# Output phase rework: eight input slots that also hold the sum and feed the store, two sigmoid slots, a longer unrolled period, and a re-laid arena

A Trainium2 kernel in raw Bass, reviewed for correctness before it was run.

## The reference

~~~python
import numpy as np
import jax
import jax.numpy as jnp
def _softmax(x, axis=-1):
    return jax.nn.softmax(x, axis=axis)
def _gelu(x):
    return jax.nn.gelu(x, approximate=True)
def _silu(x):
    return jax.nn.silu(x)
def _sigmoid(x):
    return jax.nn.sigmoid(x)
def _layernorm(x, axis=-1, eps=1e-05):
    m = jnp.mean(x, axis=axis, keepdims=True)
    v = jnp.var(x, axis=axis, keepdims=True)
    return (x - m) / jnp.sqrt(v + eps)
def _scatter_add(tgt, idx, src, axis=0):
    return tgt.at[idx].add(src)
def _segment_sum(src, seg, n):
    return jax.ops.segment_sum(src, seg, n)
kernel_name = 'mk_gnn_preln_d1_gnn_r32_5e6e5a'
def setup_inputs(seed: int=0):
    np.random.seed(seed)
    _w = jnp.asarray
    def _rec_inputs():
        import jax
        import jax.numpy as jnp
        _gk = jax.random.key(seed)
        x = -0.0003713 + 1 * jax.random.normal(jax.random.fold_in(_gk, 1), (50000, 256), jnp.float32)
        src = jax.random.randint(jax.random.fold_in(_gk, 2), (25000,), 0, 50000, jnp.int32)
        dst = jnp.minimum((50000 * jax.random.uniform(jax.random.fold_in(_gk, 3), (25000,)) ** 2.0).astype(jnp.int32), 49999)
        _o = jnp.argsort(dst, stable=True)
        src = src[_o]
        dst = dst[_o]
        edge_attr_256 = -6.47781e-05 + 0.999943 * jax.random.normal(jax.random.fold_in(_gk, 12), (25000, 256), jnp.float32)
        return (x, src, dst, edge_attr_256)
    x, src, dst, edge_attr_256 = _rec_inputs()
    def _L0_gnn_setup():
        import jax, jax.numpy as jnp
        import numpy as np
        N_NODES = 50000
        N_EDGES = 25000
        DIM2 = 256
        N_TYPES = 256
        N_HEADS = 4
        TEMP = 1.0
        key = jax.random.key(seed)
        ks = jax.random.split(key, 8)
        src_embedding = jax.random.normal(ks[0], (N_NODES, DIM2), jnp.float32)
        edge_embedding = jax.random.normal(ks[1], (N_EDGES, DIM2), jnp.float32)
        src_idx = jax.random.randint(ks[2], (N_EDGES,), 0, N_NODES)
        dst_idx = jax.random.randint(ks[3], (N_EDGES,), 0, N_NODES)
        W_fc = jax.random.normal(ks[4], (N_TYPES, DIM2), jnp.float32) / np.sqrt(DIM2)
        b_fc = jnp.zeros((N_TYPES,), jnp.float32)
        Q = jax.random.normal(ks[5], (N_HEADS, N_TYPES), jnp.float32) / np.sqrt(N_TYPES)
        Wg = jax.random.normal(ks[6], (N_HEADS, N_TYPES), jnp.float32) / np.sqrt(N_TYPES)
        bg = jnp.zeros((N_HEADS,), jnp.float32)
        return {'src_embedding': src_embedding, 'edge_embedding': edge_embedding, 'W_fc': W_fc, 'b_fc': b_fc, 'Q': Q, 'Wg': Wg, 'bg': bg, 'src_idx': src_idx, 'dst_idx': dst_idx}
    _L0_gnn_all = _L0_gnn_setup()
    _L0_gnn_in = {k: v for k, v in _L0_gnn_all.items() if k in ('W_fc', 'b_fc', 'Q', 'Wg', 'bg')}
    del _L0_gnn_all
    return {'x': x, 'src': src, 'dst': dst, 'edge_attr_256': edge_attr_256, 'L0_gnn_W_fc': _L0_gnn_in['W_fc'], 'L0_gnn_b_fc': _L0_gnn_in['b_fc'], 'L0_gnn_Q': _L0_gnn_in['Q'], 'L0_gnn_Wg': _L0_gnn_in['Wg'], 'L0_gnn_bg': _L0_gnn_in['bg']}
def reference(x, src, dst, edge_attr_256, L0_gnn_W_fc, L0_gnn_b_fc, L0_gnn_Q, L0_gnn_Wg, L0_gnn_bg):
    import jax
    import jax.numpy as jnp
    def _L0_gnn_ref(src_embedding, edge_embedding, W_fc, b_fc, Q, Wg, bg, src_idx, dst_idx):
        import jax, jax.numpy as jnp
        import numpy as np
        N_NODES = 50000
        N_EDGES = 25000
        DIM2 = 256
        N_TYPES = 256
        N_HEADS = 4
        TEMP = 1.0
        msg = jax.nn.relu(src_embedding[src_idx] + edge_embedding)
        p = msg @ W_fc.T + b_fc
        scores = p @ Q.T / TEMP
        smax = jax.ops.segment_max(scores, dst_idx, num_segments=N_NODES)
        smax = jnp.where(jnp.isfinite(smax), smax, 0.0)
        w = jnp.exp(scores - smax[dst_idx])
        denom = jax.ops.segment_sum(w, dst_idx, num_segments=N_NODES)
        alpha = w / jnp.maximum(denom[dst_idx], 1e-09)
        pooled = jnp.stack([jax.ops.segment_sum(alpha[:, h:h + 1] * p, dst_idx, num_segments=N_NODES) for h in range(N_HEADS)], axis=1)
        deg = jax.ops.segment_sum(jnp.ones((p.shape[0],), p.dtype), dst_idx, num_segments=N_NODES)
        mean_p = jax.ops.segment_sum(p, dst_idx, num_segments=N_NODES) / jnp.maximum(deg, 1.0)[:, None]
        gate = jax.nn.softmax(mean_p @ Wg.T + bg, axis=-1)
        predict = jax.nn.sigmoid(jnp.einsum('nh,nht->nt', gate, pooled))
        return predict
    h = jnp.maximum(_layernorm(x, axis=-1), 0.0)
    x = x + _L0_gnn_ref(h, edge_attr_256, L0_gnn_W_fc, L0_gnn_b_fc, L0_gnn_Q, L0_gnn_Wg, L0_gnn_bg, src, dst)
    return x
_drawn_inputs = setup_inputs
def setup_inputs(seed=0):
    import zlib
    import numpy as np
    out = dict(_drawn_inputs(seed))
    spreads = {'L0_gnn_b_fc': (0.0, 0.737), 'L0_gnn_bg': (0.0, 0.8)}
    factors = {'L0_gnn_Q': 6.237, 'L0_gnn_Wg': 8.0}
    for name, (base, spread) in spreads.items():
        noise = np.random.default_rng([zlib.crc32(name.encode()), seed]).standard_normal(out[name].shape)
        drawn = base * np.exp(spread * noise) if base else spread * noise
        out[name] = jnp.asarray(drawn.astype(out[name].dtype))
    for name, factor in factors.items():
        out[name] = (out[name] * factor).astype(out[name].dtype)
    return out
~~~

## The kernel before

This version passed the check below.

Parts that the change does not touch are left out, as marked.

~~~python
from contextlib import ExitStack
import concourse.bass as bass
from concourse import mybir
F32 = mybir.dt.float32
I32 = mybir.dt.int32
ALU = mybir.AluOpType
ACT = mybir.ActivationFunctionType
AX = mybir.AxisListType
P = 128
BIG = 1.0e30
LN_EPS = 1e-5
BODY = 16
ADD_LAG, TURN_LAG, RELU_LAG, MUL_LAG, OUT_LAG = 1, 2, 3, 4, 6
def gnn_layer(nc, x, src, dst, edge_attr, w_fc, b_fc, q_w, g_w, b_g, out):
    N, D = x.shape
    E = src.shape[0]
    T = w_fc.shape[0]
    H = q_w.shape[0]
    K = 2 * H
    C = 2 * H + 1
    KD, KT = D // P, T // P
    TILES = -(-E // P)
    LAST = E - (TILES - 1) * P
    BLK = -(-TILES // P)
    TP = BLK * P
    NODES = -(-N // P)
    NP1 = NODES + 1
    PAD = 1 << 16
    SHIFT = P.bit_length() - 1
    NT = T + K
    RING = 124
    QUADS = -(-TILES // 4)
    STAGE = 8
    SPILL = TILES - RING - STAGE
    BEHIND = 12
    AHEAD_OF_PE = 36
    FIRST = 8
    TAIL = 16
    PARTS, PART = 4, 147
    COLS = PARTS * PART
    COUNT_ROW = 96
    TURNS_IN = (0, 1, 6)
    assert RING % 4 == 0 and SPILL % STAGE == 0 and SPILL <= RING and TILES % 4 == 0
    LN_GROUPS = ([(t, 1) for t in (0, 1)] + [(t, 2) for t in (2, 4, 6)] + [(t, 4) for t in range(8, TILES - 8, 4)]
                 + [(t, 2) for t in range(TILES - 8, TILES - 2, 2)] + [(t, 1) for t in (TILES - 2, TILES - 1)])
    LN_GROUP_OF = [g for g, (t0, n) in enumerate(LN_GROUPS) for _ in range(n)]
    MEASURED_IN = ([-3, -2, -1, -1, 0, 1, 2, 3, 4, 4, 5, 5] + [t - 6 for t in range(12, TILES - 8)]
                   + [TILES - 12, TILES - 11] + [t - 4 for t in range(TILES - 6, TILES - 2)]
                   + [t - 3 for t in (TILES - 2, TILES - 1)])
    COLLECTED_IN = [MEASURED_IN[t0 + n - 1] for t0, n in LN_GROUPS]
    assert len(LN_GROUP_OF) == len(MEASURED_IN) == TILES and MEASURED_IN == sorted(MEASURED_IN)
    assert all(c + 2 < t0 + 1 for c, (t0, n) in zip(COLLECTED_IN, LN_GROUPS))
    GROUP = 4
    GROUPS = -(-NODES // GROUP)
    STEPS = TILES + NODES - 1
    AHEAD = 12
    HALF = AHEAD // 2
    TURNS = STEPS // AHEAD
    NEEDS = STEPS // HALF
    WORDS = 2 * HALF
    HALVES = -(-STEPS // HALF)
    THREES = -(-(N // (GROUP * P)) // 3)
    POS = 12
    SLOTS = POS // 4
    assert STEPS % HALF and HALF % 3 == 0 and STEPS + AHEAD < 1024 and GROUPS < 128 and POS <= 16
    assert all((j * 683) >> 13 == j // POS for j in range(NODES))
    assert COLS == HALVES * HALF and TILES - P <= COUNT_ROW and THREES * 3 <= P
    FULL = N // (GROUP * P)
    assert GROUPS == FULL + 1 and FULL % 2 == 1
    LAST_WHOLE = (N - FULL * GROUP * P) // P
    XS, YS = 4, 4
    PERIOD = 12
    ROUNDS = FULL // PERIOD
    BY_POOL = (0,)
    assert FULL % 4 == 1 and (FULL - 1) % 4 in BY_POOL
    assert PERIOD % SLOTS == 0 and PERIOD % XS == 0 and LAST_WHOLE == 2 and N % P and FULL % PERIOD == 1
    scratch = nc.dram_tensor("p_spill", [SPILL // 4 * P, 4 * T], F32).ap()
    words_out = nc.dram_tensor("words", [P, 16], I32).ap()
    with ExitStack() as ctx:
        def sb(name, shape, dt=F32):
            return ctx.enter_context(nc.sbuf_tensor(name, shape, dt))
        def sem(name):
            return ctx.enter_context(nc.semaphore(name))
        bank = ctx.enter_context(nc.psum_tensor("bank", [P, 8, 512], F32))
        p_keep = sb("p_keep", [P, RING + STAGE, T])
        arena = sb("arena", [P, 10240])
        logits = sb("logits", [P, TP, K])
        w_all = sb("w_all", [P, KD, NT])
# ... lines 89 to 115 left out
        few = sb("few", [P, 2 * P], I32)
        needs_of, done_of, free_of = few[0:1, :], few[32:33, :], few[64:65, :]
        o = 0
        xg = arena[:, o:o + BODY * D].rearrange("p (t d) -> p t d", d=D); o += BODY * D
        ea = arena[:, o:o + BODY * D].rearrange("p (t d) -> p t d", d=D); o += BODY * D
        u = arena[:, o:o + 4 * D].rearrange("p (t d) -> p t d", d=D); o += 4 * D
        msg_t = arena[:, o:o + 4 * D].rearrange("p (t c e) -> p t c e", c=KD, e=P); o += 4 * D
        assert o <= 10240
        RW = BLK * P
        o = XS * GROUP * D
        run = arena[:, o:o + C * RW].rearrange("p (k e) -> p k e", k=C); o += C * RW
        tot = arena[:, o:o + C * RW].rearrange("p (k e) -> p k e", k=C); o += C * RW
        w_run = arena[:, o:o + H * RW].rearrange("p (k e) -> p k e", k=H); o += H * RW
        def small(base, o, *dims):
            n = 1
            for d in dims:
                n *= d
            flat_ = base[:, o:o + n]
            names = "abcd"[:len(dims)]
            if len(dims) > 1:
                flat_ = flat_.rearrange("p (" + " ".join(names) + ") -> p " + " ".join(names),
                                        **{k: d for k, d in zip(names[1:], dims[1:])})
            return flat_, o + n
        far_m, o = small(arena, o, BLK, 2, H)
        m_all, o = small(arena, o, BLK, 2, H)
        ex, o = small(arena, o, BLK, 2, H)
        dg, o = small(arena, o, BLK, 2)
        mn, o = small(arena, o, BLK, 2, H)
        mx, o = small(arena, o, BLK, 2)
        assert o <= 10240, o
        after_rows = logits[:, :, :].rearrange("p t k -> p (t k)")
        top = after_rows[:, 0:H * RW].rearrange("p (k e) -> p k e", k=H)
        o = H * RW
        chain = after_rows[0:C, o:o + 2 * (TP + 1)].rearrange("p (s t) -> p s t", s=2)
        chain_pads = after_rows[0:C, o:o + 2 * (TP + 1):2 * (TP + 1) - 1]; o += 2 * (TP + 1)
        own, o = small(after_rows, o, BLK, 2, C)
        far, o = small(after_rows, o, BLK, 2, C)
        far_w, o = small(after_rows, o, BLK, 2, C)
        se, o = small(after_rows, o, BLK, 2)
        gain, o = small(after_rows, o, BLK, 2, H)
        assert o <= TP * K, o
        sel_1 = after_rows[:, 0:BLK * STEPS].rearrange("p (b s) -> p b s", b=BLK)
        assert BLK * STEPS <= H * RW + 2 * (TP + 1)
        spare = spread[:, :, :].rearrange("p k n -> p (k n)")
        o = 0
        joins = spare[:, o:o + RW + 1]; o += RW + 1
        neg = spare[:, o:o + RW + 1]; o += RW + 1
        in_first = spare[:, o:o + RW]; o += RW
        in_last = spare[:, o:o + RW]; o += RW
        less = spare[:, o:o + RW]; o += RW
        cm, o = small(spare, o, BLK, 2)
        one_node, o = small(spare, o, BLK)
# ... lines 168 to 171 left out
        keep_cols, o = small(spare, o, BLK, 2, C)
        assert o <= AHEAD * P, o
        w_flat = w_all[:, :, :].rearrange("p c n -> p (c n)")
        assert 2 * TP <= KD * NT
        keep_neg = w_flat[0:C, 0:2 * TP].rearrange("p (s t) -> p s t", s=2)
        keep_row = wgt[0:C, 0:2 * TP].rearrange("p (s t) -> p s t", s=2)
        w_of_tile = lambda b, h: w_run[:, h, b * P:(b + 1) * P]
        pair = lambda a: a.rearrange("p (g k) e -> p g k e", g=2)
        xin = arena[:, 0:XS * GROUP * D].rearrange("p (s q d) -> p s q d", s=XS, q=GROUP)
        yout = arena[:, XS * GROUP * D:(XS + YS) * GROUP * D].rearrange("p (s q d) -> p s q d", s=YS, q=GROUP)
        tail = p_keep[:, RING - TAIL:RING, :].rearrange("p t d -> p (t d)")
        o = 0
# ... lines 184 to 207 left out
        step_of = tab[:, o:o + BLK]; o += BLK
        assert o <= 48
        o = 16
        words = tab_i[:, 0:16]
# ... lines 212 to 215 left out
        low_i, high_i = tab_i[0:THREES, o:o + 1], tab_i[0:THREES, o + 1:o + 2]; o += 2
        assert o <= 48
        pads_set = sem("pads_set")
        tile_0_in = sem("tile_0_in")
# ... lines 220 to 242 left out
        chain_ready, chain_turned = sem("chain_ready"), sem("chain_turned")
        diff_ready, exp_done = sem("diff_ready"), sem("exp_done")
        c_ready, wgt_summed, wgt_ready = sem("c_ready"), sem("wgt_summed"), sem("wgt_ready")
        spread_ready, stepped = sem("spread_ready"), sem("stepped")
        p_ready, zeroed = sem("p_ready"), sem("zeroed")
        reloaded = [sem("reloaded0"), sem("reloaded1")]
        sig_done, summed, last_summed = sem("sig_done"), sem("summed"), sem("last_summed")
        x_in = [sem(f"x_in{k}") for k in range(XS)]
        x_pool = [sem(f"x_pool{k}") for k in range(XS)]
        stored = [sem(f"stored{k}") for k in range(YS)]
        def rows_of(t):
            return LAST if t == TILES - 1 else P
        def x_row(t):
            return p_keep[0:rows_of(t), t, :] if t < RING else xg[0:rows_of(t), t % BODY, :]
        bound_by_shape = "the slot is below RING + STAGE and the place below POS by how the table is made"
        block = ctx.enter_context(nc.Block())
        @block.sync
        def _(sp):
            for half in range(2):
                sp.sem_inc(spilled[half], 16)
            ea_rows = edge_attr[0:(TILES - 1) * P, :].rearrange("(t p) d -> p t d", p=P)
            def load_ea(quad):
# ... lines 265 to 267 left out
                if quad < QUADS - 1:
                    sp.dma_start(to, ea_rows[:, 4 * quad:4 * quad + 4, :]).then_inc(ea_in[quad % 4], 16)
                else:
                    sp.dma_start(to[:, 0:3, :], ea_rows[:, 4 * quad:4 * quad + 3, :]).then_inc(ea_in[quad % 4], 16)
                    sp.dma_start(to[0:LAST, 3, :], edge_attr[(TILES - 1) * P:E, :]).then_inc(ea_in[quad % 4], 16)
# ... lines 273 to 279 left out
            def load_tiles(tile, dram, e0, done_):
# ... lines 281 to 283 left out
                sp.dma_start(tile[n:n + 1, 1, 0:LAST], dram[whole:E].rearrange("(t e) -> t e", t=1)).then_inc(done_, 16)
            with nc.allow_non_contiguous_dma(reason="the indices of the first tiles, turned, once"):
                sp.dma_start(idx[:, 0:1], src[0:P].rearrange("(t e) -> e t", e=P)).then_inc(tile_0_in, 16)
                sp.dma_start(idx[:, 1:FIRST], src[P:FIRST * P].rearrange("(t e) -> e t", e=P)).then_inc(first_in, 16)
# ... lines 288 to 297 left out
            sp.wait_ge(pads_set, 4)
            with nc.allow_non_contiguous_dma(reason="one node for each tile, twice, once"):
                ends_of = dst[0:whole].rearrange("(t e) -> t e", e=P)
                sp.dma_start(next_i[1:P, 0, 0:1], ends_of[0:P - 1, P - 1:P]).then_inc(next_in, 16)
# ... lines 302 to 327 left out
            for half in range(2):
                sp.wait_ge(spilled[half], 16 + 16 * len(range(half, SPILL // 4, 2)))
            sp.wait_ge(words_in, 64)
            sp.wait_ge(c_ready, 1)
            sp.sem_inc(p_ready, RING)
            def reload(quad, half):
                steps = sp.value_load(free_of[:, bass.ds(4 * quad + 3, 1)], min_val=AHEAD + 1, max_val=STEPS + AHEAD)
                sp.wait_ge(stepped, steps)
                sp.dma_start(p_keep[:, bass.ds(4 * quad, 4), :].rearrange("p t d -> p (t d)"),
                             scratch[bass.ds(quad * P, P), :]).then_inc(reloaded[half], 16)
            reload(0, 0)
            reload(1, 1)
# ... lines 340 to 351 left out
        def _(pool):
# ... lines 353 to 360 left out
            pool.iota(step_nj, pattern=[[1, HALF]], base=0, channel_multiplier=HALF).then_inc(const_set, 1)
            pool.iota(end_k, pattern=[[GROUP, 3]], base=GROUP + AHEAD, channel_multiplier=3 * GROUP).then_inc(const_set, 1)
            pool.iota(column[:, :], pattern=[[1, P]], base=0, channel_multiplier=0).then_inc(const_set, 1)
            pool.iota(count_i, pattern=[[1, COLS]], base=0, channel_multiplier=0).then_inc(const_set, 1)
            pool.memset(logits[:, TILES - 1:TP, :], 0.0).then_inc(const_set, 1)
            pool.wait_ge(tile_0_in, 16)
            for t in range(TILES):
# ... lines 368 to 380 left out
                pool.indirect_dma_start(out=x_row(t), out_offset=None, in_=x,
                                        in_offset=bass.IndirectOffsetOnAxis(ap=idx[0:rows_of(t), t:t + 1], axis=0),
                                        ).then_inc(gathered[k], 16)
            sums = tot[:, 0:H, :]
# ... lines 385 to 396 left out
            pool.wait_ge(gain_ready, 1)
            by_head = lambda a: a.rearrange("p h (b e) -> p h b e", b=BLK)
            gain_of = gain[:, :, 0, :].rearrange("p b h -> p h b").unsqueeze(3).broadcast_to([P, H, BLK, P])
            pool.tensor_tensor(by_head(sums), by_head(w_run), gain_of, ALU.mult).then_inc(by_first_done, 1)
            pool.wait_ge(by_first_done, 1)
            pool.tensor_tensor(tot[:, 0:2, :], tot[:, 0:2, :], tot[:, 2:4, :], ALU.add).then_inc(by_first_done, 1)
            pool.wait_ge(by_first_done, 2)
            pool.tensor_tensor(tot[:, 0, :], tot[:, 0, :], tot[:, 1, :], ALU.add).then_inc(by_first_done, 1)
            x_later = x[0:FULL * GROUP * P, :].rearrange("(t p) d -> p t d", p=P)
            def add_four(g0, first, more):
                for slot in range(4):
                    pool.wait_ge(sig_done, g0 + slot + 1)
                    if first or slot not in BY_POOL:
                        pool.wait_ge(x_in[slot], g0 * 4 + 16)
                    else:
                        pool.wait_ge(x_pool[slot], g0 * 4)
                    pool.tensor_tensor(yout[:, slot, :, :], yout[:, slot, :, :], xin[:, slot, :, :],
                                       ALU.add).then_inc(summed, 1)
                    if slot in more:
                        pool.wait_ge(summed, g0 + slot + 1)
                        pool.dma_start(xin[:, slot, :, :], x_later[:, bass.ds((g0 + slot + XS) * GROUP, GROUP), :]
                                       ).then_inc(x_pool[slot], 16)
            add_four(0, True, BY_POOL)
            with pool.Fori(1, FULL // 4 - 1) as four:
                add_four(four * 4, False, BY_POOL)
            add_four(FULL - FULL % 4 - 4, False, [k for k in BY_POOL if FULL - FULL % 4 + k < FULL])
        @block.scalar
        def _(act):
            def normalize(t):
                m, n = t % BODY, rows_of(t)
                act.wait_ge(norm_ready, LN_GROUP_OF[t] + 1)
                if t >= 4:
                    act.wait_ge(turned, t - 4 + 1)
                nc.scalar.activation(u[0:n, t % 4, :], x_row(t), ACT.Relu, bias=negmr[0:n, m:m + 1],
                                     scale=rstd[0:n, m:m + 1]).then_inc(ln_done, 1)
            def relu(t):
# ... lines 433 to 436 left out
                nc.scalar.activation(msg_t[:, t % 4, :, 0:n],
                                     bank[:, TURNS_IN[t % len(TURNS_IN)], 0:D].rearrange("p (c e) -> p c e", c=KD)[:, :, 0:n],
                                     ACT.Relu).then_inc(relu_done, 1)
            def root(g):
# ... lines 441 to 445 left out
            act.dma_start(qg[H:K, :], g_w).then_inc(w_in, 16)
            with nc.allow_non_contiguous_dma(reason="one column of biases, once"):
                act.dma_start(b_col, b_fc.rearrange("(c p) -> p c", p=P)).then_inc(b_in, 16)
            act.dma_start(bias[:, 0:T], b_fc.rearrange("(a n) -> a n", a=1).broadcast_to([P, T])).then_inc(b_in, 16)
# ... lines 450 to 454 left out
            for k in range(MEASURED_IN[0], TILES + RELU_LAG):
                if 0 <= k < TILES:
                    normalize(k)
                if 0 <= k - RELU_LAG:
                    relu(k - RELU_LAG)
                for g in range(len(LN_GROUPS)):
                    if COLLECTED_IN[g] == k - 1:
                        root(g)
# ... lines 463 to 469 left out
                    copy_rows(rel[:, 3 * PART:STEPS], 3)
                elif k == 50:
                    copy_rows(step_tile[:, 0:2 * PART], 4)
                elif k == 54:
                    copy_rows(step_tile[:, 2 * PART:STEPS], 5)
            x_rows = x[0:FULL * GROUP * P, :].rearrange("(t p) d -> p t d", p=P)
            def load_x(g, slot):
                act.dma_start(xin[:, slot, :, :], x_rows[:, bass.ds(g * GROUP, GROUP), :]).then_inc(x_in[slot], 16)
            act.wait_ge(ln_done, TILES)
            for g in range(XS):
                load_x(g, g)
            act.wait_ge(keep_turned, 1)
            turned_keep = bank[0:C, 5, :].rearrange("p (s t) -> p s t", s=2)
            nc.scalar.activation(keep_row, turned_keep, ACT.Copy).then_inc(keep_set, 1)
            nc.scalar.activation(keep_neg, turned_keep, ACT.Copy, scale=BIG, bias=-BIG).then_inc(keep_set, 1)
            act.wait_ge(diff_ready, 1)
            nc.scalar.activation(w_run, w_run, ACT.Exp).then_inc(exp_done, 1)
            act.wait_ge(diff_ready, 2)
            nc.scalar.activation(ex, ex, ACT.Exp).then_inc(exp_done, 1)
            act.wait_ge(diff_ready, 3)
            nc.scalar.activation(run[:, 0:H, :], run[:, 0:H, :], ACT.Exp).then_inc(exp_done, 1)
            act.wait_ge(diff_ready, 4)
            nc.scalar.activation(mn, mn, ACT.Exp).then_inc(exp_done, 1)
            def clear(z):
                nc.scalar.activation(bank[:, 2 * z:2 * z + 2, :], zero[:, 0:1].unsqueeze(2).broadcast_to([P, 2, 512]),
                                     ACT.Copy).then_inc(zeroed, 1)
            nc.scalar.activation(eps[:, 0:1], zero[:, 0:1], ACT.Sigmoid)
            act.wait_ge(rows_read, 1)
            for z in range(SLOTS):
                clear(z)
            act.wait_ge(words_in, 64)
            act.wait_ge(wgt_ready, 1)
            o_rows = out[0:FULL * GROUP * P, :].rearrange("(t p) d -> p t d", p=P)
            last_row = (FULL * GROUP + LAST_WHOLE) * P
            def load_last_x():
                slot = FULL % XS
                act.dma_start(xin[:, slot, 0:LAST_WHOLE, :],
                              x[FULL * GROUP * P:last_row, :].rearrange("(t p) d -> p t d", p=P)
                              ).then_inc(x_in[slot], 16)
                act.dma_start(xin[0:N % P, slot, LAST_WHOLE, :], x[last_row:N, :]).then_inc(x_in[slot], 16)
            def places(z, n):
                return bank[:, 2 * z:2 * z + 2, :].rearrange("p b (h t) -> p (b h) t", h=2)[:, 0:n, :]
            def sigmoid(g, k, steps):
                act.wait_ge(stepped, steps)
                nc.scalar.activation(yout[:, k % YS, :, :], places(k % SLOTS, GROUP), ACT.Sigmoid).then_inc(sig_done, 1)
            def steps_of(three):
                word = act.value_load(done_of[:, bass.ds(three, 1)], min_val=0, max_val=(1 << 30) - 1)
                return word & 1023, (word >> 10) & 1023, word >> 20
            def store(g, slot):
                act.wait_ge(summed, g + 1)
                act.dma_start(o_rows[:, bass.ds(g * GROUP, GROUP), :], yout[:, slot, :, :]).then_inc(stored[slot], 16)
            def store_last_whole():
                act.wait_ge(last_summed, 1)
                act.dma_start(o_rows[:, (FULL - 1) * GROUP:FULL * GROUP, :], yout[:, (FULL - 1) % YS, :, :]
                              ).then_inc(stored[(FULL - 1) % YS], 16)
            for k in range(PERIOD):
                if k % 3 == 0:
                    steps = steps_of(k // 3)
                if k >= YS:
                    act.wait_ge(stored[k % YS], 16 * (k // YS))
                sigmoid(k, k, steps[k % 3])
                act.wait_ge(sig_done, k + 1)
                clear(k % SLOTS)
                if k:
                    store(k - 1, (k - 1) % YS)
                if k + 3 >= XS and (k + 3) % XS not in BY_POOL:
                    load_x(k + 3, (k + 3) % XS)
            with act.Fori(1, ROUNDS - 1) as r:
                for k in range(PERIOD):
                    g = r * PERIOD + k
                    if k % 3 == 0:
                        steps = steps_of(r * (PERIOD // 3) + k // 3)
                    act.wait_ge(stored[k % YS], r * (16 * PERIOD // YS) + 16 * (k // YS))
                    sigmoid(g, k, steps[k % 3])
                    act.wait_ge(sig_done, g + 1)
                    clear(k % SLOTS)
                    store(g - 1, (k - 1) % YS)
                    if (k + 3) % XS not in BY_POOL:
                        load_x(g + 3, (k + 3) % XS)
            for g in range((ROUNDS - 1) * PERIOD, FULL):
                if g % 3 == 0:
                    steps = steps_of(g // 3)
                act.wait_ge(stored[g % YS], 16 * (g // YS))
                sigmoid(g, g, steps[g % 3])
                if g + SLOTS < GROUPS:
                    act.wait_ge(sig_done, g + 1)
                    clear(g % SLOTS)
                store(g - 1, (g - 1) % YS)
                if g + 3 < FULL and (g + 3) % XS not in BY_POOL:
                    load_x(g + 3, (g + 3) % XS)
                elif g + 3 == FULL:
                    load_last_x()
            slot = FULL % YS
            act.wait_ge(stored[slot], 16 * (FULL // YS))
            act.wait_ge(stepped, STEPS + AHEAD)
            last = places(FULL % SLOTS, LAST_WHOLE + 1)
            nc.scalar.activation(yout[:, slot, 0:LAST_WHOLE, :], last[:, 0:LAST_WHOLE, :], ACT.Sigmoid).then_inc(sig_done, 1)
            nc.scalar.activation(yout[0:N % P, slot, LAST_WHOLE, :], last[0:N % P, LAST_WHOLE, :],
                                 ACT.Sigmoid).then_inc(sig_done, 1)
            store_last_whole()
            act.wait_ge(last_summed, 3)
            act.dma_start(out[FULL * GROUP * P:last_row, :].rearrange("(t p) d -> p t d", p=P),
                          yout[:, slot, 0:LAST_WHOLE, :]).then_inc(stored[slot], 16)
            act.dma_start(out[last_row:N, :], yout[0:N % P, slot, LAST_WHOLE, :]).then_inc(stored[slot], 16)
            for k in range(YS):
                act.wait_ge(stored[k], 16 * len(range(k, GROUPS, YS)) + (16 if k == slot else 0))
        @block.tensor
        def _(pe):
            pe.wait_ge(const_set, 10)
            pe.wait_ge(src_f32, 1)
            for b in range(BLK):
                last = nc.tensor.transpose(bank[:, 6, b * P:(b + 1) * P], src_f[:, b, :], ident[:, :])
            last.then_inc(src_turned, 1)
            pe.wait_ge(w_in, 48)
            for c in range(KD):
                for t in range(KT):
                    last = nc.tensor.transpose(bank[:, 7, c * T + t * P:c * T + (t + 1) * P],
                                               w_nat[:, t, c * P:(c + 1) * P], ident[:, :])
            last.then_inc(w_turned, 1)
            for t in range(KT):
                last = nc.tensor.transpose(bank[:, 5, t * K:(t + 1) * K], qg[:, t * P:(t + 1) * P],
                                           ident[0:K, 0:K])
            last.then_inc(qg_turned, 1)
            pe.wait_ge(q_t_ready, 1)
            pe.wait_ge(b_in, 48)
            for c in range(KD + 1):
                for t in range(KT):
                    lhs = b_col[:, t:t + 1].broadcast_to([P, P]) if c == KD else w_nat[:, t, c * P:(c + 1) * P]
                    last = nc.tensor.matmul(bank[:, 4, c * K:(c + 1) * K], lhs, q_t[:, t, :],
                                            start=(t == 0), stop=(t == KT - 1))
            last.then_inc(wq_done, 1)
            rows_in_block = (P, COUNT_ROW)
            def sum_small():
# ... lines 603 to 612 left out
                nc.tensor.matmul(bank[:, 7, HALF + 3:HALF + 4], dst_f[:, 0, :], ident[:, 0:1],
                                 start=True, stop=True).then_inc(table_summed, 1)
            def sum_rel(part):
                if part:
                    pe.wait_ge(rows_copied, part)
                else:
                    pe.wait_ge(table_step, 16)
                for b in range(BLK):
                    n = (P, COUNT_ROW + 1)[b]
                    last = nc.tensor.matmul(bank[:, 7, 0:PART], change[0:n, b, :],
                                            after[0:n, b, part * PART:(part + 1) * PART],
                                            start=(b == 0), stop=(b == BLK - 1))
                last.then_inc(table_summed, 1)
            def sum_tiles(half):
                pe.wait_ge(rows_copied, PARTS + half)
                for b in range(BLK):
                    n = rows_in_block[b]
                    last = nc.tensor.matmul(bank[:, 7, 0:2 * PART], ones[0:n, :],
                                            after[0:n, b, half * 2 * PART:(half + 1) * 2 * PART],
                                            start=(b == 0), stop=(b == BLK - 1))
                last.then_inc(table_summed, 1)
            def turn(t):
                n = rows_of(t)
                pe.wait_ge(added, t + 1)
                if t >= len(TURNS_IN):
                    pe.wait_ge(relu_done, t - len(TURNS_IN) + 1)
                for c in range(KD):
                    last = nc.tensor.transpose(bank[:, TURNS_IN[t % len(TURNS_IN)], c * P:c * P + n],
                                               u[0:n, t % 4, c * P:(c + 1) * P], ident[0:n, 0:n])
                last.then_inc(turned, 1)
            def multiply(t):
                n = rows_of(t)
# ... lines 645 to 647 left out
                for c in range(KD):
                    last = nc.tensor.matmul(bank[0:n, 2 + t % 4, 0:NT], msg_t[:, t % 4, c, 0:n], w_all[:, c, :],
                                            start=(c == 0), stop=(c == KD - 1))
                last.then_inc(multiplied, 1)
            pe.wait_ge(idx_ready, 1)
            for k in range(TILES + MUL_LAG):
# ... lines 654 to 674 left out
            for k in range(K):
# ... lines 676 to 678 left out
                if k in (1, H - 1, K - 1):
                    last.then_inc(rows_turned, 1)
            def turn_ends(cols, m, b0):
                for side in range(2):
# ... lines 683 to 686 left out
            def turn_chain(m, count):
                pe.wait_ge(chain_ready, count)
                for b in range(BLK):
                    for side in range(2):
                        o = 2 * P + (2 * b + side) * C
                        last = nc.tensor.transpose(bank[:, 7, o:o + m], chain[0:m, side, b * P + side:(b + 1) * P + side],
                                                   ident[0:m, 0:m])
                last.then_inc(chain_turned, 1)
            edge_of = lambda b, side: b * P + (P - 1) * side
            pe.wait_ge(node_step, 8)
# ... lines 697 to 703 left out
            pe.wait_ge(selected, BLK)
            pe.wait_ge(c_ready, 1)
            c_of = lambda b: run[:, 8, b * P:(b + 1) * P]
            for n, o, cols in ((7, 2 * P, slice(0, P)), (6, 0, slice(P, STEPS))):
                for b in range(BLK):
                    last = nc.tensor.matmul(bank[:, n, o:o + cols.stop - cols.start], c_of(b), sel_1[:, b, cols],
                                            start=(b == 0), stop=(b == BLK - 1))
                last.then_inc(wgt_summed, 1)
            places = bank[:, :, :].rearrange("p b n -> p (b n)")
            p_rows = p_keep[:, :, :].rearrange("p t d -> p (t d)")
            def steps(half, s0, k0, n, apart=3):
# ... lines 715 to 717 left out
                for k in range(n):
# ... lines 719 to 724 left out
                    nc.tensor.matmul(places[:, bass.ds(place, T)], spread[:, k0 + k, :], p_rows[:, bass.ds(p_at, T)],
                                     start=False, stop=True, skip_group_check=True).then_inc(stepped, 1)
            pe.wait_ge(words_in, 64)
            pe.sem_inc(stepped, AHEAD)
# ... lines 729 to 737 left out
        def _(dve):
# ... lines 739 to 886 left out
            def node_work(k):
                b = k % 2
                blk = slice(b * P, (b + 1) * P)
                if k == 60:
                    v.memset(joins[:, 0:RW + 1:P], 0.0).then_inc(node_step, 1)
                elif k == 62:
                    v.tensor_tensor(per_blk(same)[:, :, 1:P], dst_f[:, :, 1:P], dst_f[:, :, 0:P - 1], ALU.is_equal
# ... lines 894 to 940 left out
            def add_edge(t):
                n, q = rows_of(t), (t // 4) % 4
                dve.wait_ge(ln_done, t + 1)
                dve.wait_ge(ea_in[q], 16 * (t // BODY) + 16 + (16 if t // 4 == QUADS - 1 else 0))
                v.tensor_tensor(u[0:n, t % 4, :], u[0:n, t % 4, :], ea[0:n, t % BODY, :], ALU.add).then_inc(added, 1)
            def evict_two(t):
# ... lines 947 to 1060 left out
            then(v.tensor_tensor(run[:, 4, :], run[:, 4, :], run[:, 5, :], ALU.max))
            v.tensor_tensor(run[:, 0:H, :], run[:, 0:H, :], over_h(run[:, 4, :]), ALU.subtract).then_inc(diff_ready, 1)
            dve.wait_ge(chain_turned, 2)
            flat3 = lambda a: a.rearrange("p b s k -> p (b s) k")
# ... lines 1065 to 1096 left out
            for h in range(H):
                for b in range(BLK):
                    w_of, g_of, by_last = w_of_tile(b, h), gain[:, b, 1, h:h + 1], run[:, 5, b * P:(b + 1) * P]
                    if h == 0:
                        ins = v.tensor_scalar(by_last, w_of, g_of, None, ALU.mult)
                    else:
                        ins = v.scalar_tensor_tensor(by_last, w_of, g_of, by_last, ALU.mult, ALU.add)
                then(ins)
            then(v.tensor_tensor(total, total, tot[:, 6, :], ALU.mult))
            then(v.copy_predicated(total, in_last.bitcast(I32), run[:, 5, :]))
            dve.wait_ge(by_first_done, 3)
            then(v.copy_predicated(total, in_first.bitcast(I32), tot[:, 0, :]))
            dve.sem_inc(c_ready, 1)
            def spreads(s0, k0, n):
                dve.wait_ge(stepped, s0 + k0 + n)
                for k in range(k0, k0 + n):
                    v.tensor_scalar(spread[:, k, :], bank[:, 7, P:2 * P], rel[:, bass.ds(s0 + k, 1)],
                                    wgt[:, bass.ds(s0 + k, 1)], ALU.is_equal, ALU.mult).then_inc(spread_ready, 1)
            def need_word(n):
                return dve.value_load(needs_of[:, bass.ds(n, 1)], min_val=257, max_val=(1 << 15) - 1)
            def need(n):
                word = need_word(n)
                dve.wait_ge(p_ready, word & 255)
                dve.wait_ge(zeroed, word >> 8)
            dve.wait_ge(words_in, 64)
            first, second = need_word(0), need_word(1)
            dve.wait_ge(p_ready, first & 255)
            dve.wait_ge(zeroed, first >> 8)
            dve.wait_ge(wgt_summed, 1)
            then(v.tensor_copy(wgt[:, 0:P], bank[:, 7, 2 * P:3 * P]))
# ... lines 1127 to 1132 left out
            then(v.tensor_copy(wgt[:, P:STEPS], bank[:, 6, 0:STEPS - P]))
            with dve.Fori(1, TURNS) as turn:
                for h in range(2):
                    need(2 * turn + h)
                    spreads(turn * AHEAD, h * HALF, HALF)
            s0 = TURNS * AHEAD
            need(2 * TURNS)
            spreads(s0, 0, HALF)
            dve.wait_ge(p_ready, TILES)
            dve.wait_ge(zeroed, GROUPS)
            spreads(s0, HALF, STEPS - s0 - HALF)
            slot = (FULL - 1) % 4
            dve.wait_ge(sig_done, FULL)
            dve.wait_ge(x_pool[slot], 16 * ((FULL - 1) // 4))
            v.tensor_tensor(yout[:, slot, :, :], yout[:, slot, :, :], xin[:, slot, :, :], ALU.add).then_inc(last_summed, 1)
            slot, left = FULL % 4, N % P
            dve.wait_ge(sig_done, FULL + 2)
            dve.wait_ge(x_in[slot], 16 * (FULL // 4) + 32)
            v.tensor_tensor(yout[:, slot, 0:LAST_WHOLE, :], yout[:, slot, 0:LAST_WHOLE, :],
                            xin[:, slot, 0:LAST_WHOLE, :], ALU.add).then_inc(last_summed, 1)
            v.tensor_tensor(yout[0:left, slot, LAST_WHOLE, :], yout[0:left, slot, LAST_WHOLE, :],
                            xin[0:left, slot, LAST_WHOLE, :], ALU.add).then_inc(last_summed, 1)
_INS = ['x', 'src', 'dst', 'edge_attr_256', 'L0_gnn_W_fc', 'L0_gnn_b_fc', 'L0_gnn_Q', 'L0_gnn_Wg', 'L0_gnn_bg']
_OUTS = [((50000, 256), 'float32')]
def kernel(**inputs):
    import numpy as _np
    import concourse.bacc as _bacc
    from concourse import mybir as _mybir
    from concourse.bass_utils import run_bass_kernel_spmd as _run
    nc = _bacc.Bacc("TRN2", target_bir_lowering=False, num_devices=1)
    arrays, args = {}, []
    for name in _INS:
        a = _np.ascontiguousarray(inputs[name])
        arrays[f"in_{name}_dram"] = a
        args.append(nc.dram_tensor(f"in_{name}_dram", a.shape, _mybir.dt.from_np(a.dtype), kind="ExternalInput").ap())
    for i, (shape, dtype) in enumerate(_OUTS):
        dt = _mybir.dt.from_np(_np.dtype(dtype))
        args.append(nc.dram_tensor(f"out_{i}_dram", shape, dt, kind="ExternalOutput").ap())
# ... lines 1171 to 1174 left out
~~~

## The change

The final phase streams x in, adds the sigmoid of the pooled rows and stores the result. The change makes the sum land in the x buffer itself, so a store reads `xin` and a sigmoid slot of `yout` is free as soon as Pool has added it. That lets `yout` shrink from four slots to two and `xin` grow from four to eight in the same arena, so loads run further ahead and stores get three groups of time to finish. The softmax scratch is reordered so that the four late x slots can be loaded once the edge weights are ready.

~~~diff
--- before.py
+++ after.py
@@ -67,13 +67,15 @@
     assert COLS == HALVES * HALF and TILES - P <= COUNT_ROW and THREES * 3 <= P
     FULL = N // (GROUP * P)
     assert GROUPS == FULL + 1 and FULL % 2 == 1
     LAST_WHOLE = (N - FULL * GROUP * P) // P
-    XS, YS = 4, 4
-    PERIOD = 12
+    XS, YS = 8, 2
+    PERIOD = 24
+    EARLY_X = 4
+    IN_STORE = 3
     ROUNDS = FULL // PERIOD
-    BY_POOL = (0,)
-    assert FULL % 4 == 1 and (FULL - 1) % 4 in BY_POOL
+    BY_POOL = (0, 4)
+    assert FULL % XS == 1 and (FULL - 1) % XS in BY_POOL and PERIOD % YS == 0 and PERIOD % 3 == 0
     assert PERIOD % SLOTS == 0 and PERIOD % XS == 0 and LAST_WHOLE == 2 and N % P and FULL % PERIOD == 1
     scratch = nc.dram_tensor("p_spill", [SPILL // 4 * P, 4 * T], F32).ap()
     words_out = nc.dram_tensor("words", [P, 16], I32).ap()
     with ExitStack() as ctx:
@@ -121,10 +123,9 @@
         u = arena[:, o:o + 4 * D].rearrange("p (t d) -> p t d", d=D); o += 4 * D
         msg_t = arena[:, o:o + 4 * D].rearrange("p (t c e) -> p t c e", c=KD, e=P); o += 4 * D
         assert o <= 10240
         RW = BLK * P
-        o = XS * GROUP * D
-        run = arena[:, o:o + C * RW].rearrange("p (k e) -> p k e", k=C); o += C * RW
+        o = EARLY_X * GROUP * D
         tot = arena[:, o:o + C * RW].rearrange("p (k e) -> p k e", k=C); o += C * RW
         w_run = arena[:, o:o + H * RW].rearrange("p (k e) -> p k e", k=H); o += H * RW
         def small(base, o, *dims):
             n = 1
@@ -141,9 +142,10 @@
         ex, o = small(arena, o, BLK, 2, H)
         dg, o = small(arena, o, BLK, 2)
         mn, o = small(arena, o, BLK, 2, H)
         mx, o = small(arena, o, BLK, 2)
-        assert o <= 10240, o
+        run = arena[:, o:o + C * RW].rearrange("p (k e) -> p k e", k=C); o += C * RW
+        assert o <= 10240 and o - RW >= XS * GROUP * D, o
         after_rows = logits[:, :, :].rearrange("p t k -> p (t k)")
         top = after_rows[:, 0:H * RW].rearrange("p (k e) -> p k e", k=H)
         o = H * RW
         chain = after_rows[0:C, o:o + 2 * (TP + 1)].rearrange("p (s t) -> p s t", s=2)
@@ -248,9 +250,9 @@
         reloaded = [sem("reloaded0"), sem("reloaded1")]
         sig_done, summed, last_summed = sem("sig_done"), sem("summed"), sem("last_summed")
         x_in = [sem(f"x_in{k}") for k in range(XS)]
         x_pool = [sem(f"x_pool{k}") for k in range(XS)]
-        stored = [sem(f"stored{k}") for k in range(YS)]
+        stored = [sem(f"stored{k}") for k in range(XS)]
         def rows_of(t):
             return LAST if t == TILES - 1 else P
         def x_row(t):
             return p_keep[0:rows_of(t), t, :] if t < RING else xg[0:rows_of(t), t % BODY, :]
@@ -402,25 +404,26 @@
             pool.tensor_tensor(tot[:, 0:2, :], tot[:, 0:2, :], tot[:, 2:4, :], ALU.add).then_inc(by_first_done, 1)
             pool.wait_ge(by_first_done, 2)
             pool.tensor_tensor(tot[:, 0, :], tot[:, 0, :], tot[:, 1, :], ALU.add).then_inc(by_first_done, 1)
             x_later = x[0:FULL * GROUP * P, :].rearrange("(t p) d -> p t d", p=P)
-            def add_four(g0, first, more):
-                for slot in range(4):
+            def add_eight(eight, g0, first, more):
+                for slot in range(XS):
                     pool.wait_ge(sig_done, g0 + slot + 1)
                     if first or slot not in BY_POOL:
-                        pool.wait_ge(x_in[slot], g0 * 4 + 16)
+                        pool.wait_ge(x_in[slot], eight * 16 + 16)
                     else:
-                        pool.wait_ge(x_pool[slot], g0 * 4)
-                    pool.tensor_tensor(yout[:, slot, :, :], yout[:, slot, :, :], xin[:, slot, :, :],
+                        pool.wait_ge(x_pool[slot], eight * 16)
+                    pool.tensor_tensor(xin[:, slot, :, :], xin[:, slot, :, :], yout[:, slot % YS, :, :],
                                        ALU.add).then_inc(summed, 1)
-                    if slot in more:
-                        pool.wait_ge(summed, g0 + slot + 1)
-                        pool.dma_start(xin[:, slot, :, :], x_later[:, bass.ds((g0 + slot + XS) * GROUP, GROUP), :]
-                                       ).then_inc(x_pool[slot], 16)
-            add_four(0, True, BY_POOL)
-            with pool.Fori(1, FULL // 4 - 1) as four:
-                add_four(four * 4, False, BY_POOL)
-            add_four(FULL - FULL % 4 - 4, False, [k for k in BY_POOL if FULL - FULL % 4 + k < FULL])
+                    free = slot - IN_STORE
+                    if free in more:
+                        pool.wait_ge(stored[free], eight * 16 + 16)
+                        pool.dma_start(xin[:, free, :, :], x_later[:, bass.ds((g0 + free + XS) * GROUP, GROUP), :]
+                                       ).then_inc(x_pool[free], 16)
+            add_eight(0, 0, True, BY_POOL)
+            with pool.Fori(1, FULL // XS - 1) as eight:
+                add_eight(eight, eight * XS, False, BY_POOL)
+            add_eight(FULL // XS - 1, FULL - FULL % XS - XS, False, [k for k in BY_POOL if FULL - FULL % XS + k < FULL])
         @block.scalar
         def _(act):
             def normalize(t):
                 m, n = t % BODY, rows_of(t)
@@ -475,9 +478,9 @@
             x_rows = x[0:FULL * GROUP * P, :].rearrange("(t p) d -> p t d", p=P)
             def load_x(g, slot):
                 act.dma_start(xin[:, slot, :, :], x_rows[:, bass.ds(g * GROUP, GROUP), :]).then_inc(x_in[slot], 16)
             act.wait_ge(ln_done, TILES)
-            for g in range(XS):
+            for g in range(EARLY_X):
                 load_x(g, g)
             act.wait_ge(keep_turned, 1)
             turned_keep = bank[0:C, 5, :].rearrange("p (s t) -> p s t", s=2)
             nc.scalar.activation(keep_row, turned_keep, ACT.Copy).then_inc(keep_set, 1)
@@ -497,8 +500,11 @@
             act.wait_ge(rows_read, 1)
             for z in range(SLOTS):
                 clear(z)
             act.wait_ge(words_in, 64)
+            act.wait_ge(c_ready, 1)
+            for g in range(EARLY_X, XS):
+                load_x(g, g)
             act.wait_ge(wgt_ready, 1)
             o_rows = out[0:FULL * GROUP * P, :].rearrange("(t p) d -> p t d", p=P)
             last_row = (FULL * GROUP + LAST_WHOLE) * P
             def load_last_x():
@@ -511,69 +517,74 @@
                 return bank[:, 2 * z:2 * z + 2, :].rearrange("p b (h t) -> p (b h) t", h=2)[:, 0:n, :]
             def sigmoid(g, k, steps):
                 act.wait_ge(stepped, steps)
                 nc.scalar.activation(yout[:, k % YS, :, :], places(k % SLOTS, GROUP), ACT.Sigmoid).then_inc(sig_done, 1)
+            def load_behind(g, k, rounds):
+                slot = (k - IN_STORE) % XS
+                if slot not in BY_POOL:
+                    act.wait_ge(stored[slot], rounds * (16 * PERIOD // XS) + 16 * ((k - IN_STORE) // XS) + 16)
+                    load_x(g - IN_STORE + XS, slot)
             def steps_of(three):
                 word = act.value_load(done_of[:, bass.ds(three, 1)], min_val=0, max_val=(1 << 30) - 1)
                 return word & 1023, (word >> 10) & 1023, word >> 20
             def store(g, slot):
                 act.wait_ge(summed, g + 1)
-                act.dma_start(o_rows[:, bass.ds(g * GROUP, GROUP), :], yout[:, slot, :, :]).then_inc(stored[slot], 16)
+                act.dma_start(o_rows[:, bass.ds(g * GROUP, GROUP), :], xin[:, slot, :, :]).then_inc(stored[slot], 16)
             def store_last_whole():
                 act.wait_ge(last_summed, 1)
-                act.dma_start(o_rows[:, (FULL - 1) * GROUP:FULL * GROUP, :], yout[:, (FULL - 1) % YS, :, :]
-                              ).then_inc(stored[(FULL - 1) % YS], 16)
+                act.dma_start(o_rows[:, (FULL - 1) * GROUP:FULL * GROUP, :], xin[:, (FULL - 1) % XS, :, :]
+                              ).then_inc(stored[(FULL - 1) % XS], 16)
             for k in range(PERIOD):
                 if k % 3 == 0:
                     steps = steps_of(k // 3)
                 if k >= YS:
-                    act.wait_ge(stored[k % YS], 16 * (k // YS))
+                    act.wait_ge(summed, k - YS + 1)
                 sigmoid(k, k, steps[k % 3])
                 act.wait_ge(sig_done, k + 1)
                 clear(k % SLOTS)
                 if k:
-                    store(k - 1, (k - 1) % YS)
-                if k + 3 >= XS and (k + 3) % XS not in BY_POOL:
-                    load_x(k + 3, (k + 3) % XS)
+                    store(k - 1, (k - 1) % XS)
+                if k >= IN_STORE:
+                    load_behind(k, k, 0)
             with act.Fori(1, ROUNDS - 1) as r:
                 for k in range(PERIOD):
                     g = r * PERIOD + k
                     if k % 3 == 0:
                         steps = steps_of(r * (PERIOD // 3) + k // 3)
-                    act.wait_ge(stored[k % YS], r * (16 * PERIOD // YS) + 16 * (k // YS))
+                    act.wait_ge(summed, g - YS + 1)
                     sigmoid(g, k, steps[k % 3])
                     act.wait_ge(sig_done, g + 1)
                     clear(k % SLOTS)
-                    store(g - 1, (k - 1) % YS)
-                    if (k + 3) % XS not in BY_POOL:
-                        load_x(g + 3, (k + 3) % XS)
+                    store(g - 1, (k - 1) % XS)
+                    load_behind(g, k, r)
             for g in range((ROUNDS - 1) * PERIOD, FULL):
                 if g % 3 == 0:
                     steps = steps_of(g // 3)
-                act.wait_ge(stored[g % YS], 16 * (g // YS))
+                act.wait_ge(summed, g - YS + 1)
                 sigmoid(g, g, steps[g % 3])
                 if g + SLOTS < GROUPS:
                     act.wait_ge(sig_done, g + 1)
                     clear(g % SLOTS)
-                store(g - 1, (g - 1) % YS)
-                if g + 3 < FULL and (g + 3) % XS not in BY_POOL:
-                    load_x(g + 3, (g + 3) % XS)
-                elif g + 3 == FULL:
+                store(g - 1, (g - 1) % XS)
+                if g - IN_STORE + XS < FULL:
+                    load_behind(g, g, 0)
+                elif g - IN_STORE + XS == FULL:
+                    act.wait_ge(stored[FULL % XS], 16 * (FULL // XS))
                     load_last_x()
-            slot = FULL % YS
-            act.wait_ge(stored[slot], 16 * (FULL // YS))
+            slot, y = FULL % XS, FULL % YS
+            act.wait_ge(summed, FULL - YS + 1)
             act.wait_ge(stepped, STEPS + AHEAD)
             last = places(FULL % SLOTS, LAST_WHOLE + 1)
-            nc.scalar.activation(yout[:, slot, 0:LAST_WHOLE, :], last[:, 0:LAST_WHOLE, :], ACT.Sigmoid).then_inc(sig_done, 1)
-            nc.scalar.activation(yout[0:N % P, slot, LAST_WHOLE, :], last[0:N % P, LAST_WHOLE, :],
+            nc.scalar.activation(yout[:, y, 0:LAST_WHOLE, :], last[:, 0:LAST_WHOLE, :], ACT.Sigmoid).then_inc(sig_done, 1)
+            nc.scalar.activation(yout[0:N % P, y, LAST_WHOLE, :], last[0:N % P, LAST_WHOLE, :],
                                  ACT.Sigmoid).then_inc(sig_done, 1)
             store_last_whole()
             act.wait_ge(last_summed, 3)
             act.dma_start(out[FULL * GROUP * P:last_row, :].rearrange("(t p) d -> p t d", p=P),
-                          yout[:, slot, 0:LAST_WHOLE, :]).then_inc(stored[slot], 16)
-            act.dma_start(out[last_row:N, :], yout[0:N % P, slot, LAST_WHOLE, :]).then_inc(stored[slot], 16)
-            for k in range(YS):
-                act.wait_ge(stored[k], 16 * len(range(k, GROUPS, YS)) + (16 if k == slot else 0))
+                          xin[:, slot, 0:LAST_WHOLE, :]).then_inc(stored[slot], 16)
+            act.dma_start(out[last_row:N, :], xin[0:N % P, slot, LAST_WHOLE, :]).then_inc(stored[slot], 16)
+            for k in range(XS):
+                act.wait_ge(stored[k], 16 * len(range(k, GROUPS, XS)) + (16 if k == slot else 0))
         @block.tensor
         def _(pe):
             pe.wait_ge(const_set, 10)
             pe.wait_ge(src_f32, 1)
@@ -1140,19 +1151,19 @@
             spreads(s0, 0, HALF)
             dve.wait_ge(p_ready, TILES)
             dve.wait_ge(zeroed, GROUPS)
             spreads(s0, HALF, STEPS - s0 - HALF)
-            slot = (FULL - 1) % 4
+            slot, y = (FULL - 1) % XS, (FULL - 1) % YS
             dve.wait_ge(sig_done, FULL)
-            dve.wait_ge(x_pool[slot], 16 * ((FULL - 1) // 4))
-            v.tensor_tensor(yout[:, slot, :, :], yout[:, slot, :, :], xin[:, slot, :, :], ALU.add).then_inc(last_summed, 1)
-            slot, left = FULL % 4, N % P
+            dve.wait_ge(x_pool[slot], 16 * ((FULL - 1) // XS))
+            v.tensor_tensor(xin[:, slot, :, :], xin[:, slot, :, :], yout[:, y, :, :], ALU.add).then_inc(last_summed, 1)
+            slot, y, left = FULL % XS, FULL % YS, N % P
             dve.wait_ge(sig_done, FULL + 2)
-            dve.wait_ge(x_in[slot], 16 * (FULL // 4) + 32)
-            v.tensor_tensor(yout[:, slot, 0:LAST_WHOLE, :], yout[:, slot, 0:LAST_WHOLE, :],
-                            xin[:, slot, 0:LAST_WHOLE, :], ALU.add).then_inc(last_summed, 1)
-            v.tensor_tensor(yout[0:left, slot, LAST_WHOLE, :], yout[0:left, slot, LAST_WHOLE, :],
-                            xin[0:left, slot, LAST_WHOLE, :], ALU.add).then_inc(last_summed, 1)
+            dve.wait_ge(x_in[slot], 16 * (FULL // XS) + 32)
+            v.tensor_tensor(xin[:, slot, 0:LAST_WHOLE, :], xin[:, slot, 0:LAST_WHOLE, :],
+                            yout[:, y, 0:LAST_WHOLE, :], ALU.add).then_inc(last_summed, 1)
+            v.tensor_tensor(xin[0:left, slot, LAST_WHOLE, :], xin[0:left, slot, LAST_WHOLE, :],
+                            yout[0:left, y, LAST_WHOLE, :], ALU.add).then_inc(last_summed, 1)
 _INS = ['x', 'src', 'dst', 'edge_attr_256', 'L0_gnn_W_fc', 'L0_gnn_b_fc', 'L0_gnn_Q', 'L0_gnn_Wg', 'L0_gnn_bg']
 _OUTS = [((50000, 256), 'float32')]
 def kernel(**inputs):
     import numpy as _np
~~~

## The check

The check is the build for the chip, then a run in the instruction-level simulator with its race detector on. The run must end, and the outputs must be finite and agree with the reference within bounds. The ways it can end:

A. it passes
B. a data race: two accesses to the same memory (SBUF, PSUM or DRAM) that nothing orders, a PSUM bank conflict among them
C. a semaphore race: a wait that different increments can meet, or an increment or clear that is not ordered with a wait and can change what the wait sees
D. deadlock or hang: instructions wait on each other for ever, whether the build finds the cycle, the simulator stops, or the run times out
E. NaN or inf turns up in an output or on the way
F. wrong values: finite, but they differ from the reference by more than the check allows
G. a read of memory that was never written or still holds another tile's data, or an access out of bounds
H. the build refuses the kernel: no space, an operand or instruction that the hardware rules do not allow, or a check of the builder such as low-precision accumulation
I. the chip stops the program with an error

## The review, before the run

Constants: FULL = 97, GROUPS = 98, LAST_WHOLE = 2, N % P = 80, ROUNDS = 4. The new asserts hold: 97 % 8 = 1, 96 % 8 = 0, 97 % 24 = 1.

**Arena overlap (riskiest).**
- `tot` is 4096–6400, `w_run` 6400–7424, the small tiles 7424–7496 and `run` 7496–9800. `xin` is 0–8192 and `yout` 8192–10240.
- Slots 4–7 of `xin` cover `tot`, `w_run`, the small tiles, `run` rows 0 and 1, and part of row 2. Their loads follow `act.wait_ge(c_ready, 1)`.
- DVE raises `c_ready` after its last read of these, `then(v.copy_predicated(total, in_first..., tot[:, 0, :]))`. Pool's work is covered by `by_first_done` 3, and the activations through `diff_ready`/`exp_done`.
- After `c_ready` only PE reads scratch: `c_of`, which is `run[:, 8]` at 9544–9800. The assert `o - RW >= XS * GROUP * D` (9544 against 8192) keeps it out of `xin`.
- `run[:, 8]` lies in `yout` slot 1, first written by `sigmoid(1)`. That waits on `stepped`, raised by matmuls after the `c_of` ones in PE order. The old layout had the same dependence at slot 2.
- `run` now lies over the end of `ea`, `u` and part of `msg_t`, where it used to lie over `ea` alone. Its first DVE write must follow the last `multiply`. The shown rows come from transposed logits (`rows_turned`), which follow every multiply and eviction. Some of that DVE code is not shown, so this place deserves the least trust.

**`yout` reuse.** Before group g, ACT waits `summed >= g - 1`, so add g-2 has read the slot. For the final part the wait is 96, covering group 95, the last user of slot 1. DVE takes group 96 from slot 0 and group 97 from slot 1.

**`summed`.** Pool does eight adds, then `Fori(1, 11)` (80 adds), then eight more: groups 0–95. ACT's highest wait is 96, at `store(95)` and before the final part.

**`xin` reuse.**
- `load_behind` waits for the store of g-3, then loads g+5 into the same slot. The target is `48r + 16*((k-3)//8) + 16`. For k = 0, 1, 2 floor division gives -1, so the target is 48r, exactly the stores of slots 5, 6 and 7 so far.
- Pool reloads slot 0 after add 3 and slot 4 after add 7, behind `stored[free] >= 16*eight + 16`. Those stores are issued at ACT iterations 8e+1 and 8e+5, which need nothing later from Pool.
- Each ordinary slot has one load and one store in flight at a time, so its counts are unambiguous. This meets the Trainium skill's rule in "DMA: Bandwidth & Descriptors" of one semaphore per in-flight buffer and waiting for the full count.

**Tail counts.**
- `x_pool[0]`: 12 loads make 192, and DVE waits 16*12.
- `x_in[1]`: 12 loads plus two make 224, and DVE waits 192+32.
- `load_last_x` is issued at g = 92 after `stored[1] >= 192`; group 89 was stored at g = 90.
- Final `stored`: slot 0 reaches 208 (13 stores), slot 1 reaches 192+32 = 224, the others 192. These match the closing loop.
- `sig_done` ends at 99 and `last_summed` at 3, as waited. `zeroed` stays 3+95 = 98.

**Deadlock.** ACT waits for Pool sums up to g-1 and for stores already issued. Pool waits for sigmoids, for loads issued five groups earlier and for stores three behind. The new `c_ready` wait follows the exponentials and the first clears that DVE needs, so no cycle closes.

**Indices.** `steps_of(r * 8 + k // 3)` matches 24/3 words per period, and the tail starts at 72, a multiple of 3. ACT's last dynamic load is group 76; Pool's last in its loop is 92. Both lie inside x.

**Build and numerics.** Arena size is unchanged. Twelve semaphores are added. The longer loop body uses more register expressions, but they are short-lived. The addition only swaps operands.

Chances: A 88%, B 5%, C 1%, D 2%, E 0.5%, F 1%, G 0.5%, H 1.5%, I 0.5%.

Forecast: A

## The result

The version passed the check. It also gave the right result on a Trainium2 chip.

## Which parts matter

Each of these was run through the same check:

- the change without its part at lines 520 to 536 (from `act.dma_start(o_rows[:, bass.ds(g * GROUP, GROUP), :], yout[:, slot, :`) of the kernel before: was refused by the build ("IndexError: index 7 for dimension 1 is out of range [0, 2) for [128, 2, 4, 256]. Note bass does not support negative indexing. /   line 1182, in kernel: gnn_layer(nc, *args) /   line 426, in gnn_layer: @block.scalar")
- the change without its part at lines 557 to 1154 (from `store(g - 1, (g - 1) % YS)`) of the kernel before: failed with a data race ("RaceCondition: Single-core race (core 0) / READ(arena) without proper synchronization with prior op WRITE(arena) that updates x_in1 to 160, but this READ only waited on x_in1 >= 144. Both are SDMA packets (numbered per (queue, engine) ring, over the whole run, in the order their producers registered them): prior is packets on HWDGE queue of Activation (qActDynamicHW) engines 0,1,2,3,4,5,6,7,8,9,10,11,12,13,14,15 (#130 on engine 0); current is packets on HWDGE queue of Activation (qActDynamicHW) engines 0,1,2,3,4,5,6,7,8,9,10,11,12,13,14,15 (#136 on engin")

## Why

Sizes: FULL = 97, GROUPS = 98, XS = 8, YS = 2, PERIOD = 24. The check accepted the whole version with the race detector on. Two runs with a part left out show that the store source and the slot arithmetic must change together.

**Where the store reads.** The sum now lands in `xin`, and `store` sends `xin[:, slot, :, :]` with `slot` counted modulo XS.
- With lines 520 to 536 left old, `store` still reads `yout`, which now has two slots. The first trip position of the `Fori` calls `store(g - 1, (k - 1) % XS)` with k = 0, which gives slot 7. The build refused it: "index 7 for dimension 1 is out of range [0, 2)".
- With lines 557 to 1154 left old, the unrolled tail stores from `(g - 1) % YS`. At g = 72 that stores group 71 from slot 1 instead of slot 7. Slot 1 was just handed to the load of group 73, issued at g = 68. Group 73 is the tenth load of slot 1 (1, 9, ..., 73), so it brings `x_in1` to 160. The latest wait behind the store is Pool's for group 65, 8 * 16 + 16 = 144. The tool reported exactly 160 against 144.

**An x slot taken again while its store is in flight.** At group g, `load_behind` waits for `stored[slot]` and then loads group g+5 into the slot that group g-3 leaves. In the `Fori` the target is `rounds * (16 * PERIOD // XS)`, 48 per trip, plus 16 * ((k-3)//8) + 16. For k = 0 to 2 the floor division gives -1, so the target is 48r, the full count for slots 5, 6 and 7. Pool does the same for slots 0 and 4 with `pool.wait_ge(stored[free], eight * 16 + 16)`. For Pool's loads, a target 16 lower would let the load overwrite rows still being stored (not run).

**Two sigmoid slots.** `act.wait_ge(summed, g - YS + 1)` asks for g-1 sums, so group g-2, the last user of the slot, has been added. ACT has already waited for the same count when it stored group g-2 in the iteration before (`act.wait_ge(summed, g + 1)` in `store`), so by reading, this wait repeats an order that ACT already has.

**The arena.** Slots 4 to 7 of `xin` cover `tot`, `w_run`, the small tiles and the front of `run` (4096 to 8192). Their loads come after `act.wait_ge(c_ready, 1)`, and DVE raises that after its last read of `tot`. PE still reads `run[:, 8]`, at 9544 to 9800. That row lies above 8192, inside slot 1 of `yout`, which is first written after a wait on `stepped`. The assert `o - RW >= XS * GROUP * D` keeps the row out of `xin`. With `run` in its old place, at 4096 to 6400, row 8 would sit at 6144 to 6400 in slot 6, and the load could race with PE (not run).

**Tail counts.** Group 97 uses slot 1: twelve loads plus two make `x_in[1]` 224, and DVE waits for 192 + 32. `load_last_x` waits for `stored[1]` at 192, which group 89 completes.

**Not settled.** No run removes the `c_ready` wait, a `stored` wait or the new `run` placement alone, so their need rests on reading. The DVE lines that first write `run` over `u` and `msg_t` are left out of the listing. Their order is known only from the clean race check.

## On a chip

The simulator's race check accepts an order that the waits imply, while real DMA engines finish their shares at their own times; the Trainium skill's "DMA: Bandwidth & Descriptors" says that only the full count of 16 means all data has landed. The waits on `x_in`, `x_pool` and `stored` in the changed code ask for whole multiples of 16, and the chip run gave the right result. That run says nothing about speed.

## The review in hindsight

The forecast of A was right. The deciding step was the count under "`xin` reuse": "The target is `48r + 16*((k-3)//8) + 16`" and "For k = 0, 1, 2 floor division gives -1, so the target is 48r". That is where the slot of an earlier trip is taken again, and the numbers closed it. The arena step was equally useful, since it placed `run[:, 8]` at 9544 to 9800 and matched that to the assert. The place it trusted least, the first write of `run` over `u` and `msg_t`, proved clean.

There is one real slip, without effect. It says "ACT's last dynamic load is group 76", but that load would be at k = 23, where the slot is (23 - 3) % 8 = 4. Slot 4 is in `BY_POOL`, so ACT skips it. ACT's last load in the `Fori` is group 75, at k = 22.

## What to carry to other kernels

When a buffer changes its role or its number of slots, recompute every modulus and every wait target in the peeled first part, the loop and the unrolled tail, because they are separate code. Here a tail that kept the old modulus read a slot with a load in flight, and a store that kept the old buffer indexed past its end. For a slot that DMAs both fill and drain, name the semaphore of the earlier transfer and check the full count for that slot, including the positions whose earlier use lies in the previous trip.
